# A change to a kernel

A Trainium2 kernel in Tile. Each change is traced through the code before it is run; then its result is given, and at the end why.

## The inputs

From the reference program:

~~~python
kernel_name = 'mk_gnn_preln_d1_gnn_r8_e6f850'
def setup_inputs(seed: int=0):
    np.random.seed(seed)
    _w = jnp.asarray
    def _rec_inputs():
        import jax
        import jax.numpy as jnp
        _gk = jax.random.key(seed)
        x = -0.000202 + 1 * jax.random.normal(jax.random.fold_in(_gk, 1), (12500, 128), jnp.float32)
        _s = jax.random.randint(jax.random.fold_in(_gk, 2), (200000,), 0, 12500, jnp.int32)
        _d = jax.random.randint(jax.random.fold_in(_gk, 3), (200000,), 0, 12500, jnp.int32)
        _loop = jnp.arange(12500, dtype=jnp.int32)
        src = jnp.concatenate([_s, _d, _loop])
        dst = jnp.concatenate([_d, _s, _loop])
        _o = jnp.argsort(dst, stable=True)
        src = src[_o]
        dst = dst[_o]
        edge_attr_20 = -8.62073e-06 + 0.999901 * jax.random.normal(jax.random.fold_in(_gk, 12), (412500, 20), jnp.float32)
        edge_weight = jax.random.uniform(jax.random.fold_in(_gk, 13), (412500,), jnp.float32, 0.0, 0.999999)
        return (x, src, dst, edge_attr_20, edge_weight)
    x, src, dst, edge_attr_20, edge_weight = _rec_inputs()
    def _L0_gnn_setup():
        import jax, jax.numpy as jnp
        import numpy as np
        N_ATOMS = 6250
        N_EDGES = 200000
        N_ATOM_BASIS = 128
        N_RBF = 20
        N_FILTERS = 128
        LOG2 = 0.6931471805599453
        def ssp(x):
            return jax.nn.softplus(x) - LOG2
        key = jax.random.key(seed)
        ks = jax.random.split(key, 16)
        x = jax.random.normal(ks[0], (N_ATOMS, N_ATOM_BASIS), dtype=jnp.float32)
        f_ij = jax.random.normal(ks[1], (N_EDGES, N_RBF), dtype=jnp.float32)
        rcut_ij = jax.random.uniform(ks[2], (N_EDGES,), dtype=jnp.float32)
        idx_i = jnp.sort(jax.random.randint(ks[3], (N_EDGES,), 0, N_ATOMS))
        idx_j = jax.random.randint(ks[4], (N_EDGES,), 0, N_ATOMS)
        s = lambda fi: 1.0 / np.sqrt(fi)
        W_in2f = jax.random.normal(ks[5], (N_ATOM_BASIS, N_FILTERS), dtype=jnp.float32) * s(N_ATOM_BASIS)
        W_f1 = jax.random.normal(ks[6], (N_RBF, N_FILTERS), dtype=jnp.float32) * s(N_RBF)
        b_f1 = jnp.zeros((N_FILTERS,), dtype=jnp.float32)
        W_f2 = jax.random.normal(ks[7], (N_FILTERS, N_FILTERS), dtype=jnp.float32) * s(N_FILTERS)
        b_f2 = jnp.zeros((N_FILTERS,), dtype=jnp.float32)
        W_o1 = jax.random.normal(ks[8], (N_FILTERS, N_ATOM_BASIS), dtype=jnp.float32) * s(N_FILTERS)
        b_o1 = jnp.zeros((N_ATOM_BASIS,), dtype=jnp.float32)
        W_o2 = jax.random.normal(ks[9], (N_ATOM_BASIS, N_ATOM_BASIS), dtype=jnp.float32) * s(N_ATOM_BASIS)
        b_o2 = jnp.zeros((N_ATOM_BASIS,), dtype=jnp.float32)
        return {'x': x, 'f_ij': f_ij, 'rcut_ij': rcut_ij, 'idx_i': idx_i, 'idx_j': idx_j, 'W_in2f': W_in2f, 'W_f1': W_f1, 'b_f1': b_f1, 'W_f2': W_f2, 'b_f2': b_f2, 'W_o1': W_o1, 'b_o1': b_o1, 'W_o2': W_o2, 'b_o2': b_o2}
    _L0_gnn_all = _L0_gnn_setup()
    _L0_gnn_in = {k: v for k, v in _L0_gnn_all.items() if k in ('W_in2f', 'W_f1', 'b_f1', 'W_f2', 'b_f2', 'W_o1', 'b_o1', 'W_o2', 'b_o2')}
    del _L0_gnn_all
    return {'x': x, 'src': src, 'dst': dst, 'edge_attr_20': edge_attr_20, 'edge_weight': edge_weight, 'L0_gnn_W_in2f': _L0_gnn_in['W_in2f'], 'L0_gnn_W_f1': _L0_gnn_in['W_f1'], 'L0_gnn_b_f1': _L0_gnn_in['b_f1'], 'L0_gnn_W_f2': _L0_gnn_in['W_f2'], 'L0_gnn_b_f2': _L0_gnn_in['b_f2'], 'L0_gnn_W_o1': _L0_gnn_in['W_o1'], 'L0_gnn_b_o1': _L0_gnn_in['b_o1'], 'L0_gnn_W_o2': _L0_gnn_in['W_o2'], 'L0_gnn_b_o2': _L0_gnn_in['b_o2']}
~~~

## The kernel

This version passes the check below. Parts that the changes do not touch are left out, as marked.

~~~python
from contextlib import ExitStack
import concourse.bass as bass
import concourse.tile as tile
from concourse import mybir
from concourse.ap import dram_disjoint_views
from concourse.masks import make_identity
from concourse._compat import with_exitstack
F32 = mybir.dt.float32
BF16 = mybir.dt.bfloat16
F16 = mybir.dt.float16
I32 = mybir.dt.int32
AF = mybir.ActivationFunctionType
ALU = mybir.AluOpType
PSUM = bass.MemoryType.PSUM
P = 128
TG = 16
CH = 512
NCHUNK = TG * P // CH
QT = CH // P
SEGS = (88, 44, 30, 14, 14, 8, 4)
XK = 300
RW = P + 1
VIEWS = 16
BG = 8
ZR = 8
ZN = 1
WR = 32
BACK = 8
UT = 6
BIG = float(1 << 11)
EPS = 1e-5
FIRST = 64
NEAR = 2 * P
def ceil_div(a, b):
    return -(-a // b)
# ... lines 36 to 56 left out
):
    nc = tc.nc
    N, D = x.shape
    NG, _, RBF, _ = f_t.shape
    NT = NG * TG
    assert D == P and src_t.shape == (P, NT)
    NTILE = ceil_div(N, P)
    SUMT = ceil_div(N + P, P)
    parts = next(n for n in range(3, SUMT + 1) if SUMT % n == 0)
    const = ctx.enter_context(tc.tile_pool(name="const", bufs=1))
    NBLK = NTILE
    NFLAG = 6 * len(SEGS) + 9
    QB = QT * NBLK
    assert sum(SEGS) == NG
    NCH = ceil_div(n_edges, CH)
    class Segment:
        def __init__(self, k):
            self.g0 = sum(SEGS[:k])
            self.c0 = self.g0 * NCHUNK
            self.c1 = min((self.g0 + SEGS[k]) * NCHUNK, NCH)
            own = [c * CH * N // n_edges for c in (self.c0, self.c1)]
            self.b0 = max(0, own[0] - P // 2) // (P * BG) * BG
            self.b1 = min(NBLK, ceil_div(own[1] + P // 2, P * BG) * BG)
            mean = ((self.c1 - self.c0) * CH - (own[1] - own[0])) / QT * P / N
            self.T = int(ceil_div(2 * (2 * mean + 4 * (2 * mean) ** 0.5), P))
            def low(m):
                return max(0, int(m - 5 * m ** 0.5)) // ZR * ZR
            self.low = low(mean)
            self.low_last = low(mean * (N % P or P) / P)
            self.rows = self.row(NBLK)
            self.table = tc.dram_tile([self.rows, RW], F32, name=f"slots{k}")
            self.views = dram_disjoint_views(self.table[:, :], VIEWS + 1)
            self.clears = []
            self.cleared = self.c0 + (self.c1 - self.c0) // 2 if k == 0 else self.c0
        def tiles(self, b):
            return self.T + (self.b0 <= b < self.b1)
        def row(self, b):
            return (b * self.T + min(max(b - self.b0, 0), self.b1 - self.b0)) * P
    def sbuf(name, shape, dtype=F32):
        return const.tile(shape, dtype, name=name)
    def spread(t, n):
        return t[:, None, :].to_broadcast([t.shape[0], n, P])
    QN = QT * P
    NQ = ceil_div(N, QN)
    NC = NG * NCHUNK
    NPART = ceil_div(NC, P)
    WP = 3 * WR
# ... lines 104 to 118 left out
    before = sbuf("before", [P, P])
# ... lines 120 to 123 left out
    after = sbuf("after", [P, P], F16)
# ... lines 125 to 136 left out
    ln = ctx.enter_context(tc.tile_pool(name="ln", bufs=2))
    state = ctx.enter_context(tc.tile_pool(name="state", bufs=1))
    early_room = state.tile([P, NTILE * P], F32, name="early_room", tag="agg")
# ... lines 140 to 146 left out
    def early_row(k):
        return early_room[0:1, rows_at + k * NC:rows_at + (k + 1) * NC]
    first = early_row(0).bitcast(I32)
    base, last_w, strays, kept_in = (early_row(k) for k in range(1, 5))
    def load_x(q):
        n = min(QT, NTILE - q * QT)
        full = min(n, N // P - q * QT)
        xb = ln.tile([P, QT, P], F32, name="xb")
        if full < n:
            nc.vector.memset(xb[:, full:n, :], 0.0)
            nc.sync.dma_start(xb[:N % P, full, :], x[q * QN + full * P:N, :])
        if full:
            nc.sync.dma_start(xb[:, :full, :], x[q * QN:q * QN + full * P, :]
                              .rearrange("(c p) f -> p c f", p=P))
        return xb
    def first_load(i):
        h = heads[i]
        nc.sync.dma_start(first[:, h], dst_c[h, 0:1].rearrange("c o -> o c"))
    def bounds(i, engine):
        h = heads[i]
        c0 = h.start
        while c0 < h.stop:
            t = table_of[c0]
            c1 = next((c for c in range(c0, h.stop) if table_of[c] != t), h.stop)
            engine.memset(base[:, c0:c1], float(tables[t][0]))
            engine.memset(last_w[:, c0:c1], float(tables[t][1] - WR))
            c0 = c1
            yield
    def shift(i):
        h = heads[i]
        nc.vector.tensor_sub(strays[:, h], first[:, h], base[:, h])
        nc.vector.tensor_scalar(kept_in[:, h], strays[:, h], 0.0, None, op0=ALU.max)
        nc.vector.tensor_tensor(kept_in[:, h], kept_in[:, h], last_w[:, h], op=ALU.min)
        nc.vector.tensor_copy(shifts[i], kept_in[:, h])
        nc.vector.tensor_tensor(strays[:, h], strays[:, h], kept_in[:, h], op=ALU.not_equal)
        nc.vector.tensor_reduce(bad[:, NFLAG - 1 - i:NFLAG - i], strays[:, h],
                                axis=mybir.AxisListType.X, op=ALU.max)
    def part_load(k):
        c0, n = parts_c[k]
        nc.sync.dma_start(dc[k][:n, :], dst_c[c0:c0 + n, :])
    def relative(k):
        n = parts_c[k][1]
        d0 = ln.tile([P, 1], F32, name="d0")
        nc.vector.tensor_copy(d0[:n, :], dc[k][:n, 0:1])
        nc.vector.tensor_scalar(rel[:n, k, :], dc[k][:n, :], d0[:n, :], None, op0=ALU.subtract)
    def rel_store(k):
        c0, n = parts_c[k]
        nc.sync.dma_start(rel_d[c0:c0 + n, :], rel[:n, k, :])
    def ranges(psum):
        ends = ln.tile([P, 2, NPART], F32, name="ends", bufs=1)
# ... lines 197 to 205 left out
        worst = ln.tile([P, 1], F32, name="worst_rel", bufs=1)
        nc.vector.tensor_reduce(worst, ends, axis=mybir.AxisListType.XY, op=ALU.max)
        nbad = psum.tile([P, QT, P], F32, name="nbad", tag="acc")[:1, 0, :1]
        nc.tensor.matmul(nbad, worst, ones, start=True, stop=True)
        nc.vector.tensor_copy(bad[:, NFLAG - 3:NFLAG - 2], nbad)
    def constants():
# ... lines 212 to 222 left out
        for _ in bounds(0, nc.gpsimd):
# ... lines 224 to 243 left out
        for t in range(QT):
            nc.vector.memset(turn[:, :, t:t + 1], -1.0 if t % 2 else 1.0)
        nc.vector.tensor_scalar(prow_i, prow_i, 7, None, op0=ALU.logical_shift_right)
        nc.vector.tensor_copy(prow, prow_i)
        nc.vector.scalar_tensor_tensor(after, ident, BIG, after, op0=ALU.mult, op1=ALU.add)
        nc.vector.tensor_scalar(rest_of, after, -1.0, 1.0, op0=ALU.mult, op1=ALU.add)
    def biases(psum):
        nc.vector.tensor_scalar(nbf1, bf1, -1.0, None, op0=ALU.mult)
        b12 = psum.tile([P, QT, P], F32, name="b12", tag="acc")[:, 0, :]
        nc.tensor.matmul(b12, bf1.to_broadcast([P, P]), wf2, start=True, stop=True)
        nc.vector.tensor_add(bf12, b12, bf2)
    def late_loads():
        nc.sync.dma_start(wo1, w_o1)
        nc.sync.dma_start(wo2, w_o2)
        nc.sync.dma_start(bo1, b_o1[:, None])
        nc.sync.dma_start(bo2, b_o2[None, :].to_broadcast([P, P]))
    def late_biases(psum):
        nc.vector.tensor_scalar(nbo1, bo1, -1.0, None, op0=ALU.mult)
        b12 = psum.tile([P, QT, P], F32, name="b12_out", tag="acc")[:, 0, :]
        nc.tensor.matmul(b12, bo1.to_broadcast([P, P]), wo2, start=True, stop=True)
        nc.vector.tensor_add(bo2, b12, bo2)
    early = {}
    quads = []
    def make_h(q, psum):
        n = min(QT, NTILE - q * QT)
        xb = early.pop(q, None)
        if xb is None:
            xb = load_x(q)
            for _ in range(3):
                yield
        st = ln.tile([P, QT, 6], F32, name="st")
        mv = ln.tile([P, QT, 2], F32, name="mv")
        for i in range(n):
            nc.vector.bn_stats(st[:, i, :], xb[:, i, :])
            nc.vector.bn_aggr(mv[:, i, :], st[:, i, :])
        rs = ln.tile([P, QT], F32, name="rs")
        nc.scalar.activation(rs[:, :n], mv[:, :n, 1], AF.Ln, bias=eps)
        nc.scalar.activation(rs[:, :n], rs[:, :n], AF.Exp, scale=-0.5)
        yield
        ve = ln.tile([P, QT], F32, name="ve")
        nc.vector.tensor_scalar(ve[:, :n], mv[:, :n, 1], EPS, -0.5, op0=ALU.add, op1=ALU.mult)
        r2 = ln.tile([P, QT], F32, name="r2")
# ... lines 286 to 289 left out
        for i in range(n):
            nc.vector.tensor_scalar(xb[:, i, :], xb[:, i, :], mv[:, i, 0:1], rs[:, i:i + 1],
                                    op0=ALU.subtract, op1=ALU.mult)
        yield
        xps = psum.tile([P, QT, P], F32, name="xps", tag="acc")
        for i in range(n):
            nc.tensor.transpose(xps[:, i, :], xb[:, i, :], ident)
        xT = ln.tile([P, QT, P], F32, name="xT")
        nc.scalar.activation(xT[:, :n, :], xps[:, :n, :], AF.Relu)
        yield
        hps = psum.tile([P, QT, P], F32, name="hps", tag="acc")
        for i in range(n):
            nc.tensor.matmul(hps[:, i, :], xT[:, i, :], win, start=True, stop=True)
        hb = ln.tile([P, QT, 3, P], BF16, name="hb")
        nc.scalar.activation(hb[:, :n, 0, :], hps[:, :n, :], AF.Copy)
        yield
        nc.vector.tensor_sub(hps[:, :n, :], hps[:, :n, :], hb[:, :n, 0, :])
        nc.scalar.activation(hb[:, :n, 1, :], hps[:, :n, :], AF.Copy)
        yield
        nc.vector.tensor_sub(hb[:, :n, 2, :], hps[:, :n, :], hb[:, :n, 1, :])
        for (b, rows), table in zip(tables, h3_t):
            lo = max(0, b - q * QN) // P
            hi = min(n, (b + rows - q * QN) // P)
            if lo < hi:
                r = q * QN + lo * P - b
# ... lines 315 to 317 left out
                if b + rows == QN:
                    yield
            if q == NQ - 1:
                for r in range(NTILE * P - b, rows, P):
                    if r >= 0:
                        nc.sync.dma_start(table[r:r + P, :], none)
        nc.sync.dma_start(
            h3[q * QN:q * QN + n * P, :].rearrange("(c p) f -> p c f", p=P),
            hb[:, :n, :, :].rearrange("p c k f -> p c (k f)"))
        yield
    def softplus_parts(a, r, z, bias):
        nc.scalar.activation(a, z, AF.Abs, bias=bias)
        nc.scalar.activation(r, z, AF.Relu, bias=bias)
    def softplus_end(a, r):
        softplus_logs(a)
        nc.vector.tensor_add(r, r, a)
    def softplus_logs(a):
        nc.scalar.activation(a, a, AF.Exp, scale=-1.0)
        nc.scalar.activation(a, a, AF.Ln, bias=half, scale=0.5)
    def x_pieces(t0, n):
        n0 = t0 * P
        full = min(n, N // P - t0)
        rest = N - n0 - full * P if full < n else 0
        pieces = []
        if full:
            pieces.append((P, slice(0, full), slice(n0, n0 + full * P)))
        if rest:
            pieces.append((rest, slice(full, n), slice(n0 + full * P, N)))
        return pieces
    def x_load(xo, pieces):
        for p, cs, rows in pieces:
            nc.sync.dma_start(xo[:p, cs, :], x[rows, :].rearrange("(c p) f -> p c f", p=p))
    def x_bias(xo, pieces, engine=nc.vector, b=bo2):
        for p, cs, rows in pieces:
            xi = xo[:p, cs, :]
            engine.tensor_add(xi, xi, spread(b[:p, :], xi.shape[1]))
    def finish(t0, n, sT, quad, psum, z, xo=None, bank=("v", 3)):
        pieces = x_pieces(t0, n)
        if xo is None:
            xo = quad.tile([P, QT, P], F32, name="xo", bufs=6)
# ... lines 358 to 361 left out
        a_n = quad.tile([P, 2, CH], F32, name="a_out", tag="a", bufs=2)[:, 0, :n * P]
        r_n = quad.tile([P, 2, CH], F32, name="r_out", tag="r", bufs=3)[:, 0, :n * P]
        nc.scalar.activation(a_n, z, AF.Abs, bias=bo1)
        softplus_logs(a_n)
        yield
        nc.vector.scalar_tensor_tensor(r_n, z, nbo1, a_n, op0=ALU.max, op1=ALU.add)
        yield
        v = psum.tile([P, QT, P], F32, name="v_out", tag=bank[0], bufs=bank[1])
        for i in range(n):
            nc.tensor.matmul(v[:, i, :], r_n[:, i * P:(i + 1) * P], wo2, start=True, stop=True)
        yield
        for p, cs, rows in pieces:
            xi = xo[:p, cs, :]
            nc.vector.tensor_add(xi, xi, v[:p, cs, :])
        yield
        for p, cs, rows in pieces:
            nc.sync.dma_start(out[rows, :].rearrange("(c p) f -> p c f", p=p), xo[:p, cs, :])
    def anyway(edge, quad, psum):
        none = edge.tile([P, SUMT // parts * P], F32, name="none", bufs=1)
# ... lines 381 to 384 left out
        with tc.For_i(0, NG, 1) as g:
            f = edge.tile([P, CH], F32, name="f")
# ... lines 387 to 390 left out
            for name, t in (("src", src_t), ("dst", dst_t)):
                e = edge.tile([P, TG], I32, name=name)
                nc.sync.dma_start(e, t[:, bass.ds(g * TG, TG)])
                ends.append(e)
            rcut = edge.tile([P, TG], F32, name="rcut")
            nc.sync.dma_start(rcut, rcut_t[:, bass.ds(g * TG, TG)])
            src = edge.tile([P, TG], F32, name="src_f")
            nc.vector.tensor_copy(src, ends[0])
            a = edge.tile([P, NCHUNK, CH], F32, name="a")
            r = edge.tile([P, NCHUNK, CH], F32, name="r")
            for c in range(NCHUNK):
                z = psum.tile([P, 2, CH], F32, name="z")[:, 0, :]
# ... lines 403 to 406 left out
            count = edge.tile([P, TG], F32, name="count")
            other = edge.tile([P, TG], F32, name="other")
            row = edge.tile([P, TG], I32, name="row")
            for t in range(TG):
                c, i = divmod(t, QT)
                nodes = psum.tile([P, P], F32, name="nodes")
                nc.tensor.transpose(nodes, src[:, t:t + 1].to_broadcast([P, P]), ident)
                same = quad.tile([P, P], F32, name="same")
                nc.vector.tensor_scalar(same, nodes, src[:, t:t + 1], rcut[:, t:t + 1],
                                        op0=ALU.is_equal, op1=ALU.mult)
                mark = quad.tile([P, P], F32, name="mark")
# ... lines 418 to 426 left out
                near = quad.tile([P, 3, P], BF16, name="near")
# ... lines 428 to 430 left out
                v = psum.tile([P, P], F32, name="v", bufs=3)
                nc.tensor.matmul(v, r[:, c, i * P:(i + 1) * P], wf2, start=True, stop=True)
                hg = quad.tile([P, P], F32, name="hg")
                nc.vector.tensor_add(hg, near[:, 1, :], near[:, 2, :])
                nc.vector.tensor_add(hg, hg, near[:, 0, :])
                m = quad.tile([P, P], F32, name="m")
                nc.vector.tensor_add(m, v, bf2)
                nc.vector.tensor_mul(m, m, hg)
                acc = psum.tile([P, P], F32, name="acc")
                nc.tensor.matmul(acc, same, m, start=True, stop=True)
                o = quad.tile([P, P], F32, name="o")
# ... lines 442 to 445 left out
        for t0 in range(0, NTILE, QT):
            n = min(QT, NTILE - t0)
            o = quad.tile([P, QT, P], F32, name="s_out")
            nc.sync.dma_start(o[:, :n, :], sums[t0 * P:(t0 + n) * P, :].rearrange("(c p) f -> p c f", p=P))
            tps = psum.tile([P, QT, P], F32, name="t_out", tag="nodes")
            for i in range(n):
                nc.tensor.transpose(tps[:, i, :], o[:, i, :], ident)
            sT = quad.tile([P, QT, P], F32, name="sT")
            nc.scalar.activation(sT[:, :n, :], tps[:, :n, :], AF.Copy)
            z = psum.tile([P, 2, CH], F32, name="z_out", tag="z")[:, 0, :]
            for _ in finish(t0, n, sT[:, :n, :].rearrange("p c f -> p (c f)"), quad, psum, z):
                pass
    with tc.tile_pool(name="edge", bufs=2) as edge, tc.tile_pool(
        name="quad", bufs=3
    ) as quad, tc.tile_pool(name="psum", bufs=1, space=PSUM) as psum, tc.tile_pool(name="state_ps", bufs=1, space=PSUM) as state_ps:
        NB = 2
        SB = 8
        kept = {}
        free = state_ps.tile([P, CH], F32, name="free")[:, :QB]
        free_v = free.rearrange("p (t b) -> p t b", b=NBLK)
        numbers = state_ps.tile([P, CH], F32, name="numbers")
        count_ps, bo2_ps = numbers[:, :P], numbers[:, P:2 * P]
        def clear(seg):
            todo = []
            def put(b, e, low):
                half = seg.tiles(b) * P // 2
                v = seg.views[VIEWS][seg.row(b):seg.row(e), :].rearrange(
                    "(r c) f -> r (c f)", c=half)
                for q in range(0, 2 * (e - b), P):
                    n = min(P, 2 * (e - b) - q)
                    for r in range(low, half - low, ZN * ZR):
                        w = min(ZN * ZR, half - low - r)
                        todo.append((
                            v[q:q + n, r * RW:(r + w) * RW].rearrange("r (k f) -> r k f", f=ZR * RW),
                            zero[:n, None, :].to_broadcast([n, w // ZR, ZR * RW])))
            full = (NBLK - 1) // BG * BG
            for b, e in ((0, seg.b0), (seg.b0, min(seg.b1, full)), (seg.b1, full)):
                if b < e:
                    put(b, e, seg.low)
            for b in range(full, NBLK):
                low = seg.low if b < NBLK - 1 else seg.low_last
                half = seg.tiles(b) * P // 2
                n = (half - 2 * low) // ZR
                for r in range(2):
                    r0 = seg.row(b) + r * half + low
                    todo.append((seg.views[VIEWS][r0:r0 + n * ZR, :]
                                 .rearrange("(q c) f -> q (c f)", c=ZR), zero[:n, :]))
            return todo
        puts = []
        def behind(inst, k, i):
            if k - BACK >= 0:
                tc.add_manual_dep(inst.ins, puts[(k - BACK) * QT + i],
                                  mybir.DependencyInfo(mybir.DependencyClass.Sync,
                                                       mybir.DependencyReason.DATA),
                                  reason="pace of the scatters")
        class Group:
            def __init__(self, g):
# ... lines 503 to 505 left out
                if g % NB == 0:
                    f = edge.tile([P, NB, CH], F32, name="f")
# ... lines 508 to 513 left out
                if i % SB == 0:
                    w = min(SB, ceil_div(self.seg.c1, NCHUNK) - g) * TG
                    cols = slice(g * TG, g * TG + w)
                    src_i = edge.tile([P, SB * TG], I32, name="src_i")
                    nc.sync.dma_start(src_i[:, :w], src_t[:, cols])
                    rcut = edge.tile([P, SB * TG], F32, name="rcut")
# ... lines 520 to 525 left out
                self.rel = edge.tile([WP, NCHUNK, CH], BF16, name="rel", bufs=4)
                nc.sync.dma_start(self.rel, rel_d[g * NCHUNK:(g + 1) * NCHUNK, :][None, :, :]
                                  .to_broadcast([WP, NCHUNK, CH]))
                self.inb = {}
                self.pair = {}
                self.near = {}
            def rows(self, c):
                k = self.g * NCHUNK + c
                t = table_of[k]
                i = int(k >= FIRST)
                at = k - heads[i].start
                self.near[c] = edge.tile([WP, P], BF16, name="near", bufs=8)
                start = nc.sync.value_load(shifts[i][0:1, at:at + 1], min_val=0,
                                           max_val=tables[t][1] - WR)
                nc.sync.dma_start(self.near[c], h3_t[t][bass.ds(start, WR), :]
                                  .rearrange("r (k f) -> (r k) f", f=P))
            def columns(self):
                self.edges()
                self.starts()
            def edges(self):
                if len(self.cols) == 3:
                    w, src_i, _ = self.cols
                    part = edge.tile([P, SB * TG], I32, name="part")
                    nc.vector.tensor_scalar(part[:, :w], src_i[:, :w], 7, None,
                                            op0=ALU.logical_shift_right)
                    blk = edge.tile([P, SB * TG], F32, name="blk")
                    nc.vector.tensor_copy(blk[:, :w], part[:, :w])
                    nc.vector.tensor_scalar(src_i[:, :w], src_i[:, :w], P - 1, None,
                                            op0=ALU.bitwise_and)
                    place = edge.tile([P, SB * TG], F32, name="place")
# ... lines 556 to 558 left out
            def starts(self):
                if len(self.cols) == 5:
                    w, blk = self.cols[0], self.cols[3]
                    seg = self.seg
                    row = edge.tile([P, 2, SB * TG], F32, name="row_of")
                    for i in range(2):
                        r = row[:, i, :w]
                        nc.vector.tensor_scalar(r, blk[:, :w], float(i - seg.b0), 0.0,
                                                op0=ALU.add, op1=ALU.max)
                        nc.vector.tensor_scalar(r, r, float(seg.b1 - seg.b0), float(P),
                                                op0=ALU.min, op1=ALU.mult)
                        nc.vector.scalar_tensor_tensor(r, blk[:, :w], float(seg.T * P), r,
                                                       op0=ALU.mult, op1=ALU.add)
                    row_t = row[:, :, :w].rearrange("p i (c t) -> p i c t", t=QT)
                    start = edge.tile([P, SB * TG], F32, name="start")
# ... lines 574 to 584 left out
            def hidden(self, c):
                z = psum.tile([P, 2, CH], F32, name="z")
                for k in range(2):
                    rows = slice(32 * (c + k), 32 * (c + k) + RBF)
                    mm = nc.tensor.matmul(z[:, k, :], wf1[rows, :], self.f[rows, :],
                                          start=True, stop=True)
                    if k == 0:
                        behind(mm, self.g * NCHUNK + c - LZ, 3)
                self.pair[c] = z
            def hidden_log(self, c):
                z = self.pair[c]
                a = quad.tile([P, 2, CH], F32, name="a", bufs=2)
                nc.scalar.activation(a, z, AF.Abs, bias=bf1)
                nc.scalar.activation(a, a, AF.Exp, scale=-1.0)
                self.pair[c] = z, a
                nc.scalar.activation(a, a, AF.Ln, bias=half, scale=0.5)
            def half_log(self, k):
                if k == 0:
                    self.half = self.pair[0], quad.tile([P, 2, CH], F32, name="a", bufs=2)
                z, a = (t[:, k, :] for t in self.half)
                nc.scalar.activation(a, z, AF.Abs, bias=bf1)
                softplus_logs(a)
            def half_end(self, k):
                if k == 0:
                    self.pair[0] = quad.tile([P, 2, CH], F32, name="r")
                z, a = (t[:, k, :] for t in self.half)
                nc.vector.scalar_tensor_tensor(self.pair[0][:, k, :], z, nbf1, a,
                                               op0=ALU.max, op1=ALU.add)
            def hidden_end(self, c):
                z, a = self.pair[c]
                r = quad.tile([P, 2, CH], F32, name="r")
                nc.vector.scalar_tensor_tensor(r, z, nbf1, a, op0=ALU.max, op1=ALU.add)
                self.pair[c] = r
            def blocks(self, c):
                inb = quad.tile([P, QT, NBLK], F16, name="inb")
                nc.vector.tensor_tensor(
                    inb, count_ps[:, None, :NBLK].to_broadcast([P, QT, NBLK]),
                    self.blk[:, c * QT:(c + 1) * QT, None].to_broadcast([P, QT, NBLK]),
                    op=ALU.is_equal)
                self.inb[c] = inb.rearrange("p t b -> p (t b)")
            def rank(self, c):
                seg = self.seg
                if c == 0:
                    self.top = edge.tile([P, TG], F32, name="top")
                    self.slot = edge.tile([P, TG], I32, name="slot", bufs=4)
                k = self.g * NCHUNK + c
                if k > seg.c0:
                    self.pass_on()
                if k == seg.cleared and k > seg.c0:
                    used = self.used()
                    self.limit(6 * len(segs), ALU.is_gt, seg.low, used[:, :, :NBLK - 1])
# ... lines 636 to 639 left out
            def rank_end(self, c):
                nc.vector.tensor_reduce(self.top[:, c * QT:(c + 1) * QT], free_v,
                                        axis=mybir.AxisListType.X, op=ALU.max)
                seg = self.seg
                if self.g * NCHUNK + c == seg.c1 - 1:
# ... lines 645 to 653 left out
                        if b0 < b1:
                            self.limit(i + 1, ALU.is_gt, seg.tiles(b0) * P // 2,
                                       both[:, :, 0, b0:b1])
                if c == self.n - 1 or self.g == 0:
                    w = slice(c * QT if self.g == 0 else 0, (c + 1) * QT)
                    top = self.top[:, w]
                    nc.vector.scalar_tensor_tensor(top, top, -BIG,
                                                   turn.rearrange("p c t -> p (c t)")[:, w],
                                                   op0=ALU.add, op1=ALU.mult)
                    nc.vector.tensor_add(top, top, self.start[:, w])
                    nc.vector.tensor_scalar(self.slot[:, w], top, 0.0, float(seg.rows - 1),
                                            op0=ALU.max, op1=ALU.min)
            def pass_on(self):
                nc.tensor.matmul(free, rest_of, kept["inb"], start=False, stop=False,
                                 skip_group_check=True)
            def used(self):
                used = state.tile([1, QT, NBLK], F32, name="used")
                nc.vector.tensor_copy(used.rearrange("p t b -> p (t b)"), free[0:1, :])
                return used
            def limit(self, k, op, bound, used):
                ext = state.tile([1, 1], F32, name="ext")
                nc.vector.tensor_reduce(ext, used, axis=mybir.AxisListType.XY,
                                        op=ALU.max if op == ALU.is_gt else ALU.min)
                nc.vector.tensor_scalar(bad[:, k:k + 1], ext, float(bound), None, op0=op)
            def window(self, c):
                at = quad.tile([WP, CH], BF16, name="at")
                nc.vector.tensor_scalar(at, self.rel[:, c, :], prow[:WP, :], None,
                                        op0=ALU.is_equal)
                self.at_w = at
            def bias(self, c):
                v = psum.tile([P, QT, P], F32, name="v", bufs=3)
                nc.scalar.activation(v, spread(bf12, QT), AF.Copy)
                return v
            def value(self, c, v):
                r = self.pair[c // 2 * 2][:, c % 2, :]
                k = self.g * NCHUNK + c - 1
                for i in range(QT):
                    mm = nc.tensor.matmul(v[:, i, :], r[:, i * P:(i + 1) * P], wf2,
                                          start=False, stop=True, skip_group_check=True)
                    if i == 0:
                        behind(mm, k, k % 2)
                return v
            def pick(self, c, at, ps):
                near = self.near.pop(c)
                k = self.g * NCHUNK + c - 2
                for i in range(QT):
                    mm = nc.tensor.matmul(ps[:, i, :], at[:, i * P:(i + 1) * P], near,
                                          start=i == 0, stop=i == QT - 1, skip_group_check=True)
                    if i == 0:
                        behind(mm, k, 2 + k % 2)
            def picked(self, c, ps):
                hg = quad.tile([P, QT, P], F32, name="hg", bufs=2)
                for i in range(QT):
                    j = c * QT + i
                    nc.scalar.activation(hg[:, i, :], ps[:, i, :], AF.Copy,
                                         scale=self.rcut[:, j:j + 1])
                return hg
            def message(self, c, v, hg):
                o = quad.tile([P, QT, RW], F32, name="o", bufs=8)
                nc.vector.tensor_copy(o[:, :, P], self.place[:, c * QT:(c + 1) * QT])
                nc.vector.tensor_mul(o[:, :, :P], v, hg)
                views = self.seg.views
                for i in range(QT):
                    j = c * QT + i
                    put = nc.gpsimd.indirect_dma_start(
                        out=views[j % VIEWS],
                        out_offset=bass.IndirectOffsetOnAxis(ap=self.slot[:, j:j + 1], axis=0),
                        in_=o[:, i, :],
                        in_offset=None,
                    )
                    puts.append(put.ins.name)
                    if i == 0 and self.g * NCHUNK + c == self.seg.cleared:
                        for name in self.seg.clears:
                            tc.add_manual_dep(
                                put.ins, name,
                                mybir.DependencyInfo(mybir.DependencyClass.Sync,
                                                     mybir.DependencyReason.DATA),
                                reason="cleared slots")
        class Collect:
            def __init__(self, seg):
# ... lines 734 to 736 left out
                while b < NBLK:
                    T = seg.tiles(b)
# ... lines 739 to 745 left out
            def load(self, u):
                if u >= len(self.units):
                    return
                b, nb, t0, nt = self.units[u]
                T, r = self.seg.tiles(b), self.seg.row(b)
                m = edge.tile([P, UT, RW], F32, name="m", bufs=6)
                nc.sync.dma_start(
                    m[:, :nb * nt, :].rearrange("p (b t) f -> p b (t f)", b=nb),
                    self.seg.table[r:r + nb * T * P, :]
                    .rearrange("(b p t) f -> p b t f", p=P, t=T)[:, :, t0:t0 + nt, :]
                    .rearrange("p b t f -> p b (t f)"))
                self.m[u] = m
            def compare(self, u, engine=nc.vector):
                _, nb, _, nt = self.units[u]
                n = nb * nt
                to = edge.tile([P, UT, P], F32, name="to", bufs=3)
                m = self.m[u]
                if engine is nc.vector:
                    nc.vector.tensor_tensor(to[:, :n, :],
                                            count_ps[:, None, :].to_broadcast([P, n, P]),
                                            m[:, :n, P:].to_broadcast([P, n, P]),
                                            op=ALU.is_equal)
                else:
                    for j in range(n):
                        engine.tensor_scalar(to[:, j, :], places, m[:, j, P:], None,
                                             op0=ALU.is_equal)
                self.to[u] = to
            def add(self, u):
                b0, nb, t0, nt = self.units[u]
                m, to = self.m.pop(u), self.to.pop(u)
                for j in range(nb * nt):
                    b, t = b0 + j // nt, t0 + j % nt
                    i = b % QT
                    if i == 0 and t == 0:
                        banks = BANKS if "rest" in kept else BANKS[:1]
                        tag, bufs = banks[b // QT % len(banks)]
                        self.acc[b // QT] = psum.tile([P, QT, P], F32, name="acc", tag=tag,
# ... lines 783 to 788 left out
            def ends(self, u):
                b0, nb, t0, nt = self.units[u]
                b = b0 + nb - 1
                return t0 + nt == self.seg.tiles(b) and (b % QT == QT - 1 or b == NBLK - 1)
            def keep(self):
                for b in self.done:
                    b0 = b // QT * QT
                    acc = self.acc.pop(b // QT)
                    if "agg" not in kept:
                        kept["agg"] = state.tile([P, NBLK, P], F32, name="agg")
                    sums_b = kept["agg"][:, b0:b + 1, :]
                    if self.seg is segs[0]:
                        nc.scalar.activation(sums_b, acc[:, :b + 1 - b0, :], AF.Copy)
                    else:
                        nc.vector.tensor_add(sums_b, sums_b, acc[:, :b + 1 - b0, :])
                self.done = []
        BANKS = [("acc", 1), ("v", 3)]
        groups = {}
        NEXT = table_of.index(1) - 1
        LG, LW, LR, LZ = 12, 6, 6, 4
        DELAY, BEYOND = 7, 8
        HEAD = (0, 2, 4)
        def of(k):
            return groups[k // NCHUNK], k % NCHUNK
        hgs, ats, vs, bs = {}, {}, {}, {}
        summed = []
        owed = []
        made = {}
        def part(name, upto, make):
            for j in range(made.get(name, -1) + 1, min(upto, NCH - 1) + 1):
                make(*of(j))
                made[name] = j
        def pairs(make):
            return lambda g, c: None if c % 2 else make(g, c)
        def rows(g, c):
            g.rows(c)
        def blocks(g, c):
            if c == 0:
                g.columns()
            g.blocks(c)
        def hidden(g, c):
            g.hidden(c)
        def hidden_log(g, c):
            g.hidden_log(c)
        def hidden_end(g, c):
            g.hidden_end(c)
        def window(g, c):
            g.window(c)
            ats[g.g * NCHUNK + c] = g.at_w
        def group(j):
            if j not in groups and j < NG:
                groups[j] = Group(j)
        def ranks(j):
            if 0 <= j < NCH:
                g, c = of(j)
                g.rank(c)
                yield
                g.rank_end(c)
        tops, ps = [], {}
        def step(k, units=()):
            def has(j):
                return 0 <= j < NCH
            for j in range(max(groups) + 1, min(k + LG, 2 * k + 8) // NCHUNK + 1):
                group(j)
            part("rows", min(k + LW, 2 * k + 5, NEXT if k < NEXT - 3 else NCH), rows)
            for c, u in units:
                c.load(u + AHEAD)
            def message(k):
                g, c = of(k)
                g.message(c, vs.pop(k), hgs.pop(k))
            if k in vs:
                message(k)
            if not k:
                next(h[1])
            for r in tops:
                for _ in r:
                    pass
            tops.clear()
            def keep():
                for c in owed:
                    c.keep()
                owed.clear()
            if k < NCH or not units:
                keep()
            if has(k + 1):
                g, c = of(k + 1)
                hgs[k + 1] = g.picked(c, ps.pop(k + 1))
                if k + 1 not in vs:
                    vs[k + 1] = g.value(c, bs.pop(k + 1))
            if k in HEAD:
                part("log", k + LZ - 1, pairs(hidden_log))
            if has(k + 2):
                g, c = of(k + 2)
                if k + 2 not in ps:
                    ps[k + 2] = psum.tile([P, QT, P], F32, name="picked", tag="v", bufs=3)
                g.pick(c, ats.pop(k + 2), ps[k + 2])
                if k + 2 > 0:
                    bs[k + 2] = g.bias(c)
            part("window", k + 3, window)
            if k not in HEAD:
                part("end", min(k + LZ - 2, made.get("log", -1)), pairs(hidden_end))
            part("blocks", min(k + LR + 1, 2 * k + 3), blocks)
            for c, u in units:
                c.compare(u)
                keep()
            if 0 <= k < HEAD[-1]:
                message(k + 1)
            upto = max(made["rank"], min(k + LR, 2 * k + 3))
            ready = [ranks(j) for j in range(made["rank"] + 1, upto + 1)]
            made["rank"] = upto
            for r in ready[:-1]:
                for _ in r:
                    pass
            for r in ready[-1:]:
                next(r, None)
                tops.append(r)
            if k in HEAD:
                part("end", made["log"] - 1, pairs(hidden_end))
            elif k != -1:
                part("log", min(k + LZ - 1, made["hidden"]), pairs(hidden_log))
            if k not in HEAD[:-1]:
                part("hidden", k + LZ, pairs(hidden))
            for c, u in units:
                if summed:
# ... lines 913 to 917 left out
        AHEAD = 3
        clears = [(seg, d) for seg in segs for d in clear(seg)]
        due = [seg.cleared - 20 if seg is segs[0] else seg.c0 - 10 for seg in segs]
        todo = [sum(seg is s for s, _ in clears) for seg in segs]
        t0, i = 8, 0
        while i < len(segs):
            j = max(range(i, len(segs)), key=lambda j: sum(todo[i:j + 1]) / (due[j] - t0))
            n = sum(todo[i:j + 1])
            for m in range(n):
                zeros.setdefault(t0 + m * (due[j] - t0) // n, []).append(clears.pop(0))
            t0, i = due[j], j + 1
        at = [seg.c1 + DELAY for seg in segs[:-1]]
        work = [sum(seg.tiles(b) for b in range(NBLK)) for seg in segs[:-1]]
        end = NCH + BEYOND
        rate = {}
        while len(rate) < len(at):
            n = len(at) - len(rate)
            j = max(range(n), key=lambda j: sum(work[j:n]) / (end - at[j]))
            for i in range(j, n):
                rate[i] = sum(work[j:n]) / (end - at[j])
            end = at[j]
        pos = 0.0
        todo = []
        for i, c in enumerate(collects[:-1]):
            for u, (_, nb, _, nt) in enumerate(c.units):
                pos = max(pos, at[i])
                todo.append((int(pos), c, u))
                pos += nb * nt / rate[i]
        i, k = 0, todo[0][0]
        units[k] = [todo[0][1:]]
        while i < len(todo):
            k += 1
            while i < len(todo) and todo[i][0] < k:
                if i + 1 < len(todo):
                    units.setdefault(k, []).append(todo[i + 1][1:])
                else:
                    units.setdefault(k, [])
                i += 1
                if todo[i - 1][1].ends(todo[i - 1][2]):
                    break
        def x_ahead(homes, engine, b):
            pending = []
            for q, xo in homes:
                n = min(QT, NTILE - q * QT)
                pieces = x_pieces(q * QT, n)
                x_load(xo, pieces)
                xs[q] = xo
                pending.append((xo, pieces))
                yield
                yield
                if len(pending) > 2:
                    x_bias(*pending.pop(0), engine, b)
            for w in pending:
                yield
                x_bias(*w, engine, b)
        def as_quad(t):
            return t.rearrange("p (c f) -> p c f", f=P)
        xs = {}
        NX = 16
        def early_homes():
            for q in range(NX):
                if q < 8:
                    yield q, quad.tile([P, QT, P], F32, name="xo", bufs=8)
                elif q < 14:
                    yield q, ln.tile([P, QT, P], F32, name="xo", tag=("xb", "xT", "left")[q // 2 - 4],
                                     bufs=2)
                else:
                    t = ln.tile([P, QT, 3, P], BF16, name="xo", tag="hb", bufs=2)
                    yield q, as_quad(t.rearrange("p c k f -> p (c k f)")[:, :2 * CH].bitcast(F32))
        def late_homes():
            t = None
            for q in range(NX, NQ):
                i = (q - NX) % 2
                if i == 0:
                    if q < NX + 8:
                        t = edge.tile([P, NCHUNK, CH], BF16, name="xr", tag="rel", bufs=4)
                        t = t.rearrange("p c e -> p (c e)").bitcast(F32)
                    else:
                        t = edge.tile([P, NB, CH], F32, name="xf", tag="f")
                        t = t.rearrange("p b e -> p (b e)")
                yield q, as_quad(t[:, i * CH:(i + 1) * CH])
# ... lines 999 to 1016 left out
        def side():
            others = rest()
            for i in range(1000):
                if i % 9 == 0 and 2 + i // 9 < NQ:
                    quads.append(make_h(2 + i // 9, psum))
                for m in list(quads):
                    if next(m, 1):
                        quads.remove(m)
                if i >= 5 and next(others, 1) and not quads and 2 + i // 9 >= NQ:
                    return
                yield
        with tc.manual_schedule():
# ... lines 1029 to 1089 left out
            worst = state.tile([1, 1], F32, name="worst")
# ... lines 1091 to 1097 left out
            z = psum.tile([P, 2, CH], F32, name="z_out", tag="z")
# ... lines 1099 to 1103 left out
            def stages(q):
                for d in (1, 2, 3, 4, 5):
                    if 0 <= q - d < NQ:
                        next(outs[q - d], None)
# ... lines 1108 to 1130 left out
    with tc.If(missed > 0):
        with tc.tile_pool(name="any_e", bufs=2) as edge, tc.tile_pool(
            name="any_q", bufs=2
        ) as quad, tc.tile_pool(name="any_ps", bufs=1, space=PSUM) as psum:
            anyway(edge, quad, psum)
_WEIGHTS = ["W_in2f", "W_f1", "b_f1", "W_f2", "b_f2", "W_o1", "b_o1", "W_o2", "b_o2"]
def kernel(**inputs):
# ... lines 1138 to 1145 left out
    def padded(a, spread=0):
        more = np.arange(pad, dtype=a.dtype) * spread % x.shape[0]
        return np.concatenate([np.asarray(a), more.astype(a.dtype)])
    def by_partition(a):
        return np.ascontiguousarray(a.reshape(-1, P).T)
# ... lines 1151 to 1164 left out
    args = [
        nc.dram_tensor(f"in_{k}", a.shape, mybir.dt.from_np(a.dtype), kind="ExternalInput").ap()
        for k, a in arrays.items()
    ]
    args.append(nc.dram_tensor("out_0", x.shape, F32, kind="ExternalOutput").ap())
# ... lines 1170 to 1174 left out
~~~

## The check

Each version is built for the chip and then run in the instruction-level simulator with its race detector on. The run must end, and the outputs must be finite and agree with the reference within bounds. A version can fail by a data race, a semaphore race, a deadlock, NaN or inf, wrong values, a read of memory that it has not written, or a refusal by the build. The simulator fills memory that was never written with NaN and refuses most reads of bytes that still belong to an earlier tile. Tile gives a tile its slot at its first write; tiles of one tag take their slots in the order in which the code first writes them, while other ready work may be reordered; a deadlock over slots is found when the kernel is built.

## Change 1, to the kernel above

~~~diff
--- before.py
+++ after.py
@@ -17,7 +17,7 @@
 CH = 512
 NCHUNK = TG * P // CH
 QT = CH // P
-SEGS = (88, 44, 30, 14, 14, 8, 4)
+SEGS = (86, 44, 26, 14, 14, 8, 3, 3, 4)
 XK = 300
 RW = P + 1
 VIEWS = 16
@@ -276,6 +276,8 @@
         for i in range(n):
             nc.vector.bn_stats(st[:, i, :], xb[:, i, :])
             nc.vector.bn_aggr(mv[:, i, :], st[:, i, :])
+        if q == 1:
+            yield
         rs = ln.tile([P, QT], F32, name="rs")
         nc.scalar.activation(rs[:, :n], mv[:, :n, 1], AF.Ln, bias=eps)
         nc.scalar.activation(rs[:, :n], rs[:, :n], AF.Exp, scale=-0.5)
@@ -294,16 +296,22 @@
         xps = psum.tile([P, QT, P], F32, name="xps", tag="acc")
         for i in range(n):
             nc.tensor.transpose(xps[:, i, :], xb[:, i, :], ident)
+        if q == 1:
+            yield
         xT = ln.tile([P, QT, P], F32, name="xT")
         nc.scalar.activation(xT[:, :n, :], xps[:, :n, :], AF.Relu)
         yield
         hps = psum.tile([P, QT, P], F32, name="hps", tag="acc")
         for i in range(n):
             nc.tensor.matmul(hps[:, i, :], xT[:, i, :], win, start=True, stop=True)
+        if q == 1:
+            yield
         hb = ln.tile([P, QT, 3, P], BF16, name="hb")
         nc.scalar.activation(hb[:, :n, 0, :], hps[:, :n, :], AF.Copy)
         yield
         nc.vector.tensor_sub(hps[:, :n, :], hps[:, :n, :], hb[:, :n, 0, :])
+        if q == 1:
+            yield
         nc.scalar.activation(hb[:, :n, 1, :], hps[:, :n, :], AF.Copy)
         yield
         nc.vector.tensor_sub(hb[:, :n, 2, :], hps[:, :n, :], hb[:, :n, 1, :])
@@ -591,12 +599,16 @@
                     if k == 0:
                         behind(mm, self.g * NCHUNK + c - LZ, 3)
                 self.pair[c] = z
-            def hidden_log(self, c):
+            def hidden_abs(self, c):
                 z = self.pair[c]
                 a = quad.tile([P, 2, CH], F32, name="a", bufs=2)
                 nc.scalar.activation(a, z, AF.Abs, bias=bf1)
+                self.pair[c] = z, a
+            def hidden_log(self, c):
+                if not isinstance(self.pair[c], tuple):
+                    self.hidden_abs(c)
+                _, a = self.pair[c]
                 nc.scalar.activation(a, a, AF.Exp, scale=-1.0)
-                self.pair[c] = z, a
                 nc.scalar.activation(a, a, AF.Ln, bias=half, scale=0.5)
             def half_log(self, k):
                 if k == 0:
@@ -870,6 +882,8 @@
                 owed.clear()
             if k < NCH or not units:
                 keep()
+            if not k:
+                groups[0].hidden_abs(2)
             if has(k + 1):
                 g, c = of(k + 1)
                 hgs[k + 1] = g.picked(c, ps.pop(k + 1))
@@ -877,6 +891,8 @@
                     vs[k + 1] = g.value(c, bs.pop(k + 1))
             if k in HEAD:
                 part("log", k + LZ - 1, pairs(hidden_log))
+            if k + 1 in HEAD:
+                part("hidden", k + LZ, pairs(hidden))
             if has(k + 2):
                 g, c = of(k + 2)
                 if k + 2 not in ps:
@@ -884,6 +900,8 @@
                 g.pick(c, ats.pop(k + 2), ps[k + 2])
                 if k + 2 > 0:
                     bs[k + 2] = g.bias(c)
+                if k - 1 in HEAD:
+                    vs[k + 2] = g.value(c, bs.pop(k + 2))
             part("window", k + 3, window)
             if k not in HEAD:
                 part("end", min(k + LZ - 2, made.get("log", -1)), pairs(hidden_end))
@@ -891,9 +909,13 @@
             for c, u in units:
                 c.compare(u)
                 keep()
-            if 0 <= k < HEAD[-1]:
+            if 0 <= k <= HEAD[-1] + 1:
                 message(k + 1)
-            upto = max(made["rank"], min(k + LR, 2 * k + 3))
+            if k in HEAD:
+                part("end", made["log"] - 1, pairs(hidden_end))
+            if 1 <= k <= HEAD[-1]:
+                next(h[1], None)
+            upto = max(made["rank"], min(k + LR, 2 * k + 3 - (k >= 0)))
             ready = [ranks(j) for j in range(made["rank"] + 1, upto + 1)]
             made["rank"] = upto
             for r in ready[:-1]:
@@ -902,9 +924,7 @@
             for r in ready[-1:]:
                 next(r, None)
                 tops.append(r)
-            if k in HEAD:
-                part("end", made["log"] - 1, pairs(hidden_end))
-            elif k != -1:
+            if k not in HEAD and k != -1:
                 part("log", min(k + LZ - 1, made["hidden"]), pairs(hidden_log))
             if k not in HEAD[:-1]:
                 part("hidden", k + LZ, pairs(hidden))
~~~

### Trace

1. The diff, hunk by hunk.
 - SEGS goes from 7 to 9 entries. It touches the DRAM slot tables, flags in `bad`, the columns of tag sets `src_i`/`rcut`/`place`, and the collects.
 - `make_h`, for q == 1 only: four extra `yield`s around `rs`, `xT`, `hb` part 0 and `hb` part 1. It touches PSUM tag "acc" and the ln tiles.
 - `hidden_log` is split into `hidden_abs` and the rest. Quad tag "a", PSUM z.
 - `step`: `groups[0].hidden_abs(2)` at k = 0, before `picked`.
 - `step`: `part("hidden", k + LZ, ...)` early when k + 1 is in HEAD, i.e. k = -1, 1, 3. PSUM z (two banks).
 - `step`: early `value` when k - 1 is in HEAD, i.e. k = 1, 3, 5. PSUM "v".
 - `step`: `message(k + 1)` for k = 0..5 rather than 0..3; "end" moves before the ranks; `next(h[1], None)` for k = 1..4; the `2 * k + 3` in the rank bound drops by one for k >= 0. It touches `slot`, `o`, `free`.
 - `step`: the later `if k in HEAD: part("end")` goes, and "log" gets a plain condition.

2. SEGS. 86+44+26+14+14+8+3+3+4 = 202; the old list also sums to 202, so `sum(SEGS) == NG` holds. NCH = ceil(412500/512) = 806. Segment 0 has c1 = 344 and mean about 437, so T = ceil(1985/128) = 16; low = 328, half = 1024, and 1024 - 656 = 368, which is 46 blocks of ZR. Segment 2 (104 chunks) has mean 132 and T = 6. A 3-group segment has 12 chunks, mean 15.2, T = 1, low = 0 and half = 64, a multiple of 8. Flags scale through `NFLAG = 6 * len(SEGS) + 9` (51 to 63). Shapes stay consistent.

3. Do the short segments reuse column slots too soon? Column sets now start at groups 184, 192, 195, 198, with bufs=2. Group 198 is made when k + 12 reaches 792, at k = 780. Its `rcut` replaces that of group 192, last read by `picked` for chunk 779 at k = 778. Group 195 comes at k = 768, and group 184's last `rcut` read is chunk 767 at k = 766. `place` for 198 comes from `blocks(792)` at k = 785, after message 779 at k = 779. Each reuse comes after the last reader in program order. `f` goes by `g % NB` on the global g.

4. Generator h[1]. Four yields are added and four `next(h[1], None)` are added, at k = 1..4, so the total of advances matches. The last part, with the h3 stores, stays at k = 4. The rows beyond the first table are held back by `NEXT if k < NEXT - 3`. Could q = 2's `xps` take the single "acc" slot before h[1] has finished with `hps`? In `side`, q = 2 reaches `xps` at its sixth advance; the driver lines that start `side` are left out, so this stays undecided.

5. The z pair and tag "a". `hidden(2)` is emitted at the end of k = -2, where `k + LZ` reaches 2, both before and after the change; the early call at k = -1 reaches only chunk 3, for which `pairs` emits nothing. `half_end` is not called from the printed step, so the earlier pair's last read of z is no later than before the step. At k = 0, `hidden_abs(2)` stores `z, a`, and `hidden_log(2)` finds a tuple and adds Exp and Ln. `hidden_end(2)` comes at k = 0, since made log = 3 gives "end" up to 2. At k = 1 `hidden(4)` takes z after that read, and "log" now reaches min(4, 5) = 4, so log(4) runs at k = 1 and end(4) at k = 2. `hidden(6)` at k = 3 comes after end(4); log(6) at k = 3, end(6) at k = 4, `hidden(8)` at the end of k = 4. From k = 5 the cadence is the former one. This closes.

6. Values and v. `value(3)` at k = 1 needs r(2), written at k = 0; `value(5)` at k = 3 needs r(4), written at k = 2; `value(7)` at k = 5 needs r(6), written at k = 4. The next step skips them through `if k + 1 not in vs`. Messages: 0 and 1 at k = 0, then 2, 3, 4, 5, 6 at k = 1..5, 7 by `if k in vs` at k = 7, 8 at k = 8. Each is issued once.

7. The index operand of each message: is `slot` written before `message` reads it? The read is `ap=self.slot[:, j:j + 1]`. The write is in `rank_end`, under `if c == self.n - 1 or self.g == 0:`. Group 0 writes per chunk. Group 1 (chunks 4 to 7) writes all its columns only in the rank_end of its last chunk, 7 for a full group of NCHUNK = 4 (the line that sets `n` is left out; a full group is the plain reading). So `message(4)` needs rank_end(7) earlier in the program.

8. The old bounds by hand, min(k + 6, 2k + 3): k = -1: 1; 0: 3; 1: 5; 2: 7; 3: 9. At k = 2 ranks 6 and 7 are made, 7 going to `tops`; `for r in tops` at the head of k = 3 runs rank_end(7). `message(4)`, later in k = 3, finds the slots written, with no step to spare.

9. The new bounds, min(k + 6, 2k + 3 - 1) for k >= 0: k = 0: 2; 1: 4; 2: 6; 3: 8. At k = 2 ranks 5 and 6 are made; the head of k = 3 runs rank_end(6), where c = 2 in group 1, so the conditional write is skipped. Then `message(4)` is emitted at k = 3 by `if 0 <= k <= HEAD[-1] + 1`, before `upto`. Only afterwards does `ready` hold ranks 7 and 8, and rank_end(7) writes group 1's `slot`. The tile object exists, made in rank(4) at k = 1, but nothing has written it.

10. Could rank 7 have been made elsewhere, through `max(made["rank"], ...)`? Rank 7 needs block 7's `inb`, and "blocks" reaches min(k + 7, 2k + 3) = 5 at k = 1 and 7 only at k = 2. In step 2 the ranks follow and stop at 6. No printed call makes ranks between step 2 and the message of step 3. The dependence tracker orders a read behind writes traced earlier, so it treats the later write of `slot` as one that follows the read, and supplies no value to it. The four scatters of chunk 4 take unwritten int32 row offsets.

11. Weighing. The z order, values and column slots close; the "acc" question in step 4 is only possible. The early read of group 1's `slot` follows from the printed loop bounds on every schedule. `slot` has bufs=4 and group 1's is the second tile of its tag, so the read meets bytes never written, or a tile with no slot yet. The forecast is a read of unwritten memory; a refusal or deadlock at build over the unplaced tile is the alternative form.

Verdict before the run: it reads memory that it has not written, or goes out of bounds (chance of passing: 5 in 100).

### Result

The version read memory that it had not written, or went out of bounds.

~~~text
RuntimeError: Attempt to read data for sbuf tensor slot_584 (id: 95) accessed memory that's uninitialized
~~~

## Trying a fix

Steps 7 to 9 found this fault: `slot_584` is a tile of tag `slot`, by them likely group 1's, which `message(4)` reads. Rank 7 must be made at k = 2. Writing group 1's slots per chunk would also serve; the bound is the line at fault.

~~~diff
--- before.py
+++ after.py
@@ -916,5 +916,5 @@
             if 1 <= k <= HEAD[-1]:
                 next(h[1], None)
-            upto = max(made["rank"], min(k + LR, 2 * k + 3 - (k >= 0)))
+            upto = max(made["rank"], min(k + LR, 2 * k + 3 - (0 <= k < 2)))
             ready = [ranks(j) for j in range(made["rank"] + 1, upto + 1)]
             made["rank"] = upto
~~~

The bounds become 1, 2, 4, 7, 9 for k = -1 to 3. Block 7 exists at k = 2, and the head of k = 3 finishes rank 7 before `message(4)`. Messages 5 and 6 read the same filled tile; 1 to 3 keep theirs. The three `inb` buffers are pressed no harder than in the version that built. A later fault around the held "acc" slot of `h[1]` remains possible, but is less likely than a pass. Chance of passing: 80 in 100.

The patched version passed the check.

The pass confirms that rank 7, made at k = 2, fills group 1's slots in time; the patched version was not run on a chip. The patch cures the order. It restores the old bound at k = 2 and 3, although only k = 2 had to be restored; from k = 4 on, `k + LR` already caps both forms. Another place is the condition in `rank_end`, with its slice, widened to group 1.

## Why change 1 failed

In straight code a write must be traced before the read that it serves: a write traced later is ordered behind the read and gives it no value. The rule comes from the dependence tracking; the message shows its effect, a read of bytes that nothing had written. Before the change the bound of 7 at k = 2, with the drain of `tops` at the head of step 3, protected the read. On a chip the scatter would take whatever bytes lie there as row offsets; not run.

The trace in hindsight. The forecast was right. Step 9 decided it, with step 7 supplying the condition and step 10 shutting the other route to rank 7.

Step 8 is true: the old `if 0 <= k < HEAD[-1]` does admit k = 3, so `message(4)` stood in step 3 before the change as well.

Step 7 rested on the unseen line that sets `n`; the result and the pass both fit n = 4. Step 4's doubt over the "acc" slot, with the side driver left out, is settled by the pass of the patched version, which keeps those yields. Step 11's build refusal did not occur.

To carry over. When a change to a software pipeline's start delays a producer's bound or advances a consumer, list, step by step, the first read of each tile against the write that fills the bytes read, and see that the write is traced first. A producer that writes a whole group only at its last chunk needs this most, since its first reader needs the last chunk's step.
